# A change to a kernel

A Trainium2 kernel in Tile. Each change is traced through the code before it is run; then its result is given, and at the end why.

## The kernel

This version passes the check below. Parts that the changes do not touch are left out, as marked.

~~~python
from contextlib import ExitStack
import concourse.bass as bass
import concourse.tile as tile
from concourse import mybir
from concourse.bass import ds
from concourse._compat import with_exitstack
from concourse.masks import make_identity
F32 = mybir.dt.float32
I32 = mybir.dt.int32
AF = mybir.ActivationFunctionType
OP = mybir.AluOpType
AX = mybir.AxisListType
ENG = mybir.EngineType
P = 128
EPS = 1e-5
class _Kernel:
    def __init__(self, ctx, tc, a, out):
        self.ctx, self.tc, self.nc, self.a, self.out = ctx, tc, tc.nc, a, out
        self.N, self.D = a["x"].shape
        self.E = a["src"].shape[0]
        self.NT = -(-self.N // P)
        self.NP = self.NT * P
        self.EC = -(-self.E // P)
        self.NB = self.NT + 1
        self.GRP = 7
        et = (P * self.EC + self.NB * (P - 1)) // P
        self.ET = -(-et // self.GRP) * self.GRP
        self.main = ctx.enter_context(tc.tile_pool(name="main", bufs=1))
        self.work = ctx.enter_context(tc.tile_pool(name="work", bufs=2))
        self.psum = ctx.enter_context(
            tc.tile_pool(name="psum", bufs=1, space=bass.MemoryType.PSUM)
        )
        self.dram = ctx.enter_context(
            tc.tile_pool(name="dram", bufs=1, space=bass.MemoryType.DRAM)
        )
    def ps_a(self, name):
        return self.psum.tile([P, 1024], F32, tag="A", name=name, bufs=2)
    def ps_b(self, name):
        return self.psum.tile([P, 512], F32, tag="B", name=name, bufs=4)
    def row_bcast(self, dst, src, n, offset=0):
        ap = bass.AP(tensor=src.tensor, offset=src.offset + offset, ap=[[0, P], [1, n]])
        self.nc.sync.dma_start(dst, ap)
    def load_values(self, row, engine, most):
        loads, values = self.nc.values_load_multi_w_load_instructions(
            row, engines=[engine], min_val=0, max_val=most,
            skip_runtime_bounds_check_because="the row is clamped", bass_reorder=False,
        )
        for ins in loads:
            self.tc.keep_in_program_order(ins)
        return values
    def constants(self):
        nc, c = self.nc, self.main
        self.ident = c.tile([P, P], F32, name="ident")
        make_identity(nc, self.ident)
        self.ones = c.tile([P, P], F32, name="ones")
        nc.vector.memset(self.ones, 1.0)
        self.before = c.tile([P, P], F32, name="before")
# ... lines 58 to 61 left out
        self.eps = c.tile([P, 1], F32, name="eps")
        nc.vector.memset(self.eps, EPS)
        assert self.ET <= 512
        iota_i = self.work.tile([P, 512], I32, name="iota_i", bufs=1)
        nc.gpsimd.iota(iota_i, pattern=[[1, 512]], base=0, channel_multiplier=0)
        self.iota = c.tile([P, 512], F32, name="iota")
        nc.vector.tensor_copy(self.iota, iota_i)
        self.norow = c.tile([P, 1], F32, name="norow")
# ... lines 70 to 73 left out
    def load_x(self):
        nc, NT = self.nc, self.NT
        self.x = self.main.tile([P, NT, self.D], F32, name="x")
        full = self.N // P
        nc.gpsimd.memset(self.x[:, NT - 1, :], 0.0)
        xr = self.a["x"][0 : full * P, :].rearrange("(t p) d -> p t d", p=P)
        for t in range(0, full, 6):
            e = min(full, t + 6)
            nc.sync.dma_start(self.x[:, t:e, :], xr[:, t:e, :])
        if full < NT:
            nc.sync.dma_start(self.x[: self.N - full * P, NT - 1, :], self.a["x"][full * P :, :])
    def layer_norm(self, name):
        nc, NT = self.nc, self.NT
        mv = self.work.tile([P, NT, 2], F32, name="ln_mv", bufs=1)
        for t in range(NT):
            st = self.work.tile([P, 6], F32, name="ln_st", bufs=4)
            nc.vector.bn_stats(st, self.x[:, t, :])
            nc.vector.bn_aggr(mv[:, t, :], st)
        rs = self.work.tile([P, NT], F32, name="ln_rs", bufs=1)
        nc.scalar.activation(rs, mv[:, :, 1], AF.Sqrt, bias=self.eps)
        nc.vector.reciprocal(rs, rs)
        xn = self.main.tile([P, NT, self.D], F32, tag="xn", name=name)
# ... lines 96 to 101 left out
    def transposed(self, src, n, name, evac=None):
        nc, c = self.nc, n // P
        pt = self.ps_b(f"ps_{name}")
        for i in range(c):
            nc.tensor.transpose(pt[:, i * P : (i + 1) * P], src[:, i * P : (i + 1) * P], self.ident)
        dst = self.work.tile([P, c, P], F32, tag=f"T{c}", name=name, bufs=3)
        (evac or nc.scalar.copy)(dst.rearrange("p c q -> p (c q)"), pt[:, :n])
        return dst
    def ranked(self, pool, key, nb, cols, tiles, name):
        nc = self.nc
        cum = pool.tile([P, nb, cols], F32, name=f"{name}_cum")
        cnt = pool.tile([P, nb], F32, name=f"{name}_cnt")
        for b in range(nb):
            nc.vector.tensor_tensor_scan(
                cum[:, b, :], self.ones_row[:, :cols], key(b), 0.0, op0=OP.mult, op1=OP.add
            )
        nc.vector.tensor_copy(cnt, cum[:, :, cols - 1])
        ps = self.ps_b(f"{name}_ps")
        nc.tensor.matmul(ps[:, :nb], self.before, cnt, start=True, stop=True)
        ps2 = self.ps_b(f"{name}_ps2")
        nc.tensor.matmul(ps2[:, :nb], self.ones, cnt, start=True, stop=True)
        n_i = pool.tile([P, nb], I32, name=f"{name}_ni")
        nc.vector.tensor_scalar(n_i, ps2[:, :nb], float(P - 1), None, op0=OP.add)
        nc.vector.tensor_scalar(n_i, n_i, 7, None, op0=OP.logical_shift_right)
        n_f = pool.tile([P, nb], F32, name=f"{name}_nf")
        nc.vector.tensor_copy(n_f, n_i)
        end = pool.tile([P, nb], F32, name=f"{name}_end")
        nc.vector.tensor_tensor_scan(
            end, self.ones_row[:, :nb], n_f, 0.0, op0=OP.mult, op1=OP.add
        )
        base = pool.tile([P, nb], F32, name=f"{name}_base")
        nc.vector.tensor_sub(base, end, n_f)
        nc.vector.tensor_scalar(base, base, float(P), -1.0, op0=OP.mult, op1=OP.add)
        nc.vector.tensor_add(base, base, ps[:, :nb])
        for b in range(nb):
            nc.scalar.activation(
                cum[:, b, :], cum[:, b, :], AF.Identity, bias=base[:, b : b + 1]
            )
        bk = pool.tile([1, tiles], F32, name=f"{name}_bk")
        nc.vector.memset(bk, 0.0)
        for b in range(nb - 1):
            nc.vector.scalar_tensor_tensor(
                bk, self.iota[0:1, :tiles], end[0:1, b : b + 1], bk, op0=OP.is_ge, op1=OP.add
            )
        return cum, bk
    def split_position(self, pool, pos, cols, tiles, name):
        nc = self.nc
        pi = pool.tile([P, cols], I32, name=f"{name}_pi")
        nc.vector.tensor_copy(pi, pos)
        lo = pool.tile([P, cols], I32, name=f"{name}_lo")
        nc.vector.tensor_scalar(lo, pi, P - 1, None, op0=OP.bitwise_and)
        hi = pool.tile([P, cols], I32, name=f"{name}_hi")
        nc.vector.tensor_scalar(hi, pi, 7, None, op0=OP.logical_shift_right)
        return pi, lo, hi
    def load_edges(self, dst, src, pad):
        nc, EC = self.nc, self.EC
        rows, rest = divmod(self.E, EC)
        nc.gpsimd.memset(dst, pad)
        done = 0
        for n in (96, rows - 96):
            nc.sync.dma_start(
                dst[done : done + n, :],
                src[done * EC : (done + n) * EC].rearrange("(p t) -> p t", t=EC),
            )
            done += n
        if rest:
            nc.sync.dma_start(
                dst[rows : rows + 1, :rest], src[rows * EC : self.E].rearrange("(p t) -> p t", p=1)
            )
    def edge_table(self, name):
        nc, ET = self.nc, self.ET
        tab = self.dram.tile([P * ET, 3], F32, name=f"{name}_tab")
        with self.tc.tile_pool(name=f"{name}_init", bufs=1) as pool:
            z = pool.tile([P, ET, 3], F32, name=f"{name}_z")
            nc.gpsimd.memset(z, 0.0)
            nc.gpsimd.memset(z[:, :, 1], -1.0)
            nc.sync.dma_start(tab.rearrange("(p k) c -> p k c", p=P), z)
        return tab
    def sort_edges(self, name, seg, other, value, value_dtype, tab):
        nc, tc, EC, NB, ET = self.nc, self.tc, self.EC, self.NB, self.ET
        rec = self.main.tile([P, EC, 3], F32, tag="rec", name=f"{name}_rec")
        to = self.main.tile([P, EC], I32, tag="to", name=f"{name}_to")
        bucket = self.main.tile([1, ET // self.GRP, 8], I32, tag="bucket", name=f"{name}_bucket")
        with tc.tile_pool(name=f"{name}_sort", bufs=1) as pool:
            seg_i = pool.tile([P, EC], I32, name=f"{name}_seg")
            self.load_edges(seg_i, seg, self.NP)
            oth_i = pool.tile([P, EC], I32, name=f"{name}_oth")
            self.load_edges(oth_i, other, 0)
            val = pool.tile([P, EC], value_dtype, name=f"{name}_val")
            self.load_edges(val, value, 0)
            part = pool.tile([P, EC], I32, name=f"{name}_part")
            nc.vector.tensor_scalar(part, seg_i, P - 1, None, op0=OP.bitwise_and)
            nc.vector.tensor_copy(rec.bitcast(I32)[:, :, 0], oth_i)
            nc.vector.tensor_copy(rec[:, :, 1], part)
            nc.vector.tensor_copy(rec[:, :, 2], val)
            nc.vector.tensor_scalar(part, seg_i, 7, None, op0=OP.logical_shift_right)
            bf = pool.tile([P, EC], F32, name=f"{name}_bf")
            nc.vector.tensor_copy(bf, part)
            def key(b):
                oh = pool.tile([P, EC], F32, name=f"{name}_oh", bufs=2)
                nc.vector.tensor_scalar(oh, bf, float(b), None, op0=OP.is_equal)
                return oh
            cum, bk = self.ranked(pool, key, NB, EC, ET, name)
            pos = pool.tile([P, EC], F32, name=f"{name}_pos")
            nc.vector.memset(pos, 0.0)
            for b in range(NB):
                nc.vector.scalar_tensor_tensor(
                    cum[:, b, :], bf, float(b), cum[:, b, :], op0=OP.is_equal, op1=OP.mult
                )
                nc.vector.tensor_add(pos, pos, cum[:, b, :])
            _, lo, hi = self.split_position(pool, pos, EC, ET, name)
            nc.vector.scalar_tensor_tensor(to, lo, float(ET), hi, op0=OP.mult, op1=OP.add)
            nc.vector.memset(bucket, 0)
            nc.vector.tensor_copy(
                bucket[:, :, : self.GRP], bk.rearrange("o (g j) -> o g j", j=self.GRP)
            )
        sent = []
        def send(t):
            s = nc.gpsimd.indirect_dma_start(
                out=tab, out_offset=bass.IndirectOffsetOnAxis(ap=to[:, t : t + 1], axis=0),
                in_=rec[:, t, :], in_offset=None,
            )
            if sent:
                tc.declare_no_dep(s.ins, group=f"{name}_sent", reason="records of other edges")
            tc.add_to_no_dep_group(f"{name}_sent", s.ins)
            sent.append(s)
        def load():
            srt = self.main.tile([P, ET, 3], F32, tag="srt", name=f"{name}_srt")
            ld = nc.sync.dma_start(srt, tab.rearrange("(p k) c -> p k c", p=P))
            for s in sent:
                tc.add_manual_dep(
                    ld.ins, s.ins.name,
                    mybir.DependencyInfo(mybir.DependencyClass.Sync, mybir.DependencyReason.DATA),
                    reason="sorted records",
                )
            return srt
        return [lambda t=t: send(t) for t in range(EC)], load, bucket
    def edge_stages(self, pool, srt, bucket, table, width, near, messages, acc):
        nc, GRP = self.nc, self.GRP
        nv = near.shape[2]
        def gather(g):
            rows = pool.tile([P, GRP, width], F32, name="rows", bufs=3)
            for j in range(GRP):
                k = g * GRP + j
                nc.gpsimd.indirect_dma_start(
                    out=rows[:, j, :], out_offset=None, in_=table,
                    in_offset=bass.IndirectOffsetOnAxis(ap=srt.bitcast(I32)[:, k, 0:1], axis=0),
                )
            at = self.load_values(bucket[0:1, g, :GRP], ENG.DVE, self.NB - 1)
            oh = pool.tile([P, GRP, P], F32, name="oh", bufs=4)
            mine = pool.tile([P, GRP, nv], F32, name="mine", bufs=3)
            for j in range(GRP):
                k = g * GRP + j
                nc.vector.tensor_scalar(
                    oh[:, j, :], self.iota[:, :P], srt[:, k, 1:2], None, op0=OP.is_equal
                )
                nc.vector.tensor_copy(mine[:, j : j + 1, :], near[:, ds(at[j], 1), :])
            return rows, oh, at, mine
        def turn(g, rows, oh, at, mine):
            pt = self.ps_a("ps_oht")
            for j in range(GRP):
                nc.tensor.transpose(pt[:, j * P : (j + 1) * P], oh[:, j, :], self.ident)
            oht = pool.tile([P, GRP, P], F32, name="oht")
            nc.scalar.copy(oht.rearrange("p j q -> p (j q)"), pt[:, : GRP * P])
            return rows, oh, at, mine, oht
        def message(g, rows, oh, at, mine, oht):
            pe = self.ps_b("ps_near")
            for j in range(GRP):
                nc.tensor.matmul(
                    pe[:, j * nv : (j + 1) * nv], oht[:, j, :], mine[:, j, :], start=True, stop=True
                )
            own = pe[:, : GRP * nv].rearrange("p (j v) -> p j v", v=nv)
            return oh, at, messages(g, rows, own)
        def add(g, oh, at, msg):
            n = msg.shape[2]
            for j in range(GRP):
                pm = self.ps_b("ps_sum")
                nc.tensor.matmul(pm[:, :n], oh[:, j, :], msg[:, j, :], start=True, stop=True)
                nc.vector.tensor_tensor(
                    acc[:, ds(at[j], 1), :], acc[:, ds(at[j], 1), :], pm[:, None, :n], op=OP.add
                )
        return gather, turn, message, add
    def pipelined(self, *stages):
        groups, done = self.ET // self.GRP, {}
        for step in range(groups + len(stages) - 1):
            for i, stage in enumerate(stages):
                g = step - i
                if 0 <= g < groups:
                    done[g] = stage(g, *done.pop(g, ()))
    def heads_features(self):
        nc, a, NT, D = self.nc, self.a, self.NT, self.D
        H, _, O = a["L0_gnn_Ws"].shape
        self.H, self.O = H, O
        HO, C = H * O, D // P
        self.W0 = HO + H
        awl = 2 * O + 1
        small = self.main
        aw = small.tile([P, H, awl], F32, name="aw")
        self.row_bcast(aw.rearrange("p h o -> p (h o)"), a["L0_gnn_aw"], H * awl)
        self.aw = aw
        self.ab = small.tile([P, H], F32, name="ab")
        self.row_bcast(self.ab, a["L0_gnn_ab"], H)
        self.table0 = self.dram.tile([self.NP, self.W0], F32, name="table0")
        self.near0 = self.main.tile([P, self.NB, H], F32, name="near0")
        nc.vector.memset(self.near0, 0.0)
        with self.tc.tile_pool(name="feat", bufs=2) as pool:
            w = pool.tile([P, C, HO + 2 * H], F32, name="w_feat", bufs=1)
            bias = pool.tile([P, HO + 2 * H], F32, name="b_feat", bufs=1)
            self.row_bcast(bias[:, :HO], a["L0_gnn_bs"], HO)
            for c in range(C):
                nc.sync.dma_start(
                    w[:, c, :HO].rearrange("p (h o) -> p h o", h=H),
                    a["L0_gnn_Ws"][:, c * P : (c + 1) * P, :].rearrange("h p o -> p h o"),
                )
            tmp = pool.tile([P, H, O], F32, name="w_tmp")
            for dst in [w[:, c, :] for c in range(C)] + [bias]:
                for i, lo in enumerate((O, 0)):
                    nc.vector.tensor_mul(
                        tmp, dst[:, :HO].rearrange("p (h o) -> p h o", h=H), aw[:, :, lo : lo + O]
                    )
                    nc.vector.tensor_reduce(
                        dst[:, HO + i * H : HO + (i + 1) * H], tmp, AX.X, OP.add
                    )
            xn = self.layer_norm("xn0")
            t0v = self.table0.rearrange("(t p) c -> p t c", p=P)
            for t0 in range(0, NT, 5):
                f = pool.tile([P, 5, HO + 2 * H], F32, name="f0")
                n = min(5, NT - t0)
                for t in range(t0, t0 + n):
                    xt = self.transposed(xn[:, t, :], D, "x_t")
                    pf = self.ps_b("ps_f0")
                    for c in range(C):
                        nc.tensor.matmul(
                            pf[:, : HO + 2 * H], xt[:, c, :], w[:, c, :],
                            start=(c == 0), stop=(c == C - 1),
                        )
                    nc.vector.tensor_add(f[:, t - t0, :], pf[:, : HO + 2 * H], bias)
                nc.vector.tensor_copy(self.near0[:, t0 : t0 + n, :], f[:, :n, HO + H :])
                nc.sync.dma_start(t0v[:, t0 : t0 + n, :], f[:, :n, : self.W0])
    def heads_edges(self, srt, bucket):
        nc, NT, H, O, GRP, ET = self.nc, self.NT, self.H, self.O, self.GRP, self.ET
        HO, W = H * O, self.W0
        with self.tc.tile_pool(name="edge0", bufs=2) as pool:
            acc = pool.tile([P, self.NB, W], F32, name="acc0", bufs=1)
            nc.gpsimd.memset(acc, 0.0)
            own = pool.tile([P, ET, H], F32, name="own", bufs=1)
            for h in range(H):
                nc.vector.tensor_scalar(
                    own[:, :, h], srt[:, :, 2], self.aw[:, h, 2 * O : 2 * O + 1],
                    self.ab[:, h : h + 1], op0=OP.mult, op1=OP.add,
                )
            def messages(g, rows, near):
                s = pool.tile([P, GRP, H], F32, name="s0")
                nc.vector.tensor_add(s, near, rows[:, :, HO:])
                nc.vector.tensor_add(s, s, own[:, g * GRP : (g + 1) * GRP, :])
                nc.vector.tensor_scalar(s, s, -1.0 / 20.0, 0.0, op0=OP.mult, op1=OP.min)
                msg = pool.tile([P, GRP, W], F32, name="msg0")
                nc.scalar.activation(msg[:, :, HO:], s, AF.Exp)
                for h in range(H):
                    nc.vector.tensor_mul(
                        msg[:, :, h * O : (h + 1) * O], rows[:, :, h * O : (h + 1) * O],
                        msg[:, :, HO + h : HO + h + 1].to_broadcast([P, GRP, O]),
                    )
                return msg
            self.pipelined(*self.edge_stages(
                pool, srt, bucket, self.table0, W, self.near0, messages, acc
            ))
            r = pool.tile([P, NT, H], F32, name="r0", bufs=1)
            nc.vector.tensor_scalar(
                acc[:, NT - 1, HO:], acc[:, NT - 1, HO:], self.norow, None, op0=OP.add
            )
            nc.vector.reciprocal(r, acc[:, :NT, HO:])
            for h in range(H):
                v = acc[:, :NT, h * O : (h + 1) * O]
                nc.vector.tensor_mul(v, v, r[:, :, h : h + 1].to_broadcast([P, NT, O]))
            nc.vector.tensor_add(self.x, self.x, acc[:, :NT, :HO])
    def experts(self, fill):
        nc, tc, a, NT, D = self.nc, self.tc, self.a, self.NT, self.D
        NE, _, HID = a["L0_ffn_w1"].shape
        C, HC = D // P, HID // P
        RT = (2 * self.NP + NE * (P - 1)) // P
        with tc.tile_pool(name="moe", bufs=2) as pool:
            xtab = self.dram.tile([self.NP, D], F32, name="xtab")
            ytab = self.dram.tile([P * RT, D], F32, name="ytab")
            ttab = self.dram.tile([P * RT, 1], I32, name="ttab")
            gw = pool.tile([P, C, NE], F32, name="gw", bufs=1)
            nc.sync.dma_start(gw, a["L0_ffn_gate_w"].rearrange("(c p) e -> p c e", p=P))
            gb = pool.tile([P, NE], F32, name="gb", bufs=1)
            self.row_bcast(gb, a["L0_ffn_gate_b"], NE)
            zt = pool.tile([P, RT], I32, name="zt", bufs=1)
# ... lines 392 to 408 left out
            def big(name):
                return pool.tile(sh, F32, name=name, bufs=1)
            def col(name, dt=F32):
                return pool.tile([P, NT], dt, name=name, bufs=1)
            def wide(v):
                return v[:, :, None].to_broadcast(sh)
# ... lines 415 to 454 left out
            tok = pool.tile([P, NT], I32, name="tok", bufs=1)
# ... lines 456 to 474 left out
            who = pool.tile([P, RT], I32, name="who", bufs=1)
            ld = nc.sync.dma_start(who, ttab.rearrange("(p k) o -> p (k o)", p=P))
            for s in sent:
                tc.add_manual_dep(
# ... lines 479 to 482 left out
            expert = pool.tile([1, RT], I32, name="expert", bufs=1)
            nc.vector.tensor_copy(expert, bk)
            per = -(-len(fill) // RT)
            for k in range(RT):
                e = self.load_values(expert[0:1, k : k + 1], ENG.SP, NE - 1)[0]
                w12 = pool.tile([P, 2, C, HID], F32, name="w12", bufs=3)
# ... lines 489 to 493 left out
                w3 = pool.tile([P, HC, D], F32, name="w3", bufs=3)
# ... lines 495 to 497 left out
                xg = pool.tile([P, D], F32, name="xg", bufs=4)
# ... lines 499 to 510 left out
                hid = pool.tile([P, HID], F32, name="hid")
# ... lines 512 to 519 left out
                y = pool.tile([P, D], F32, name="y")
# ... lines 521 to 524 left out
            for t in range(NT):
                for i in range(2):
                    yg = pool.tile([P, D], F32, name="yg", bufs=6)
# ... lines 528 to 535 left out
    def relations_features(self):
        nc, a, NT, D = self.nc, self.a, self.NT, self.D
        C = D // P
        R = a["L1_gnn_rel_emb"].shape[0]
        self.R, self.W1 = R, D + 1
        W3 = a["L1_gnn_W3"].shape[0]
        self.table1 = self.dram.tile([self.NP, D + 1], F32, name="table1")
        self.near1 = self.main.tile([P, self.NB, 1], F32, name="near1")
        nc.vector.memset(self.near1, 0.0)
        self.rel_w = self.main.tile([P, -(-R // P), D], F32, name="rel_w")
        self.rel_s = self.main.tile([P, R], F32, name="rel_s")
        with self.tc.tile_pool(name="rel", bufs=2) as pool:
            w3 = pool.tile([P, W3 // P, W3], F32, name="w3a", bufs=1)
            nc.sync.dma_start(w3, a["L1_gnn_W3"].rearrange("(c p) j -> p c j", p=P))
            av = pool.tile([P, W3], F32, name="av", bufs=1)
            self.row_bcast(av, a["L1_gnn_a"], W3)
            wv = pool.tile([P, W3 // P], F32, name="wv", bufs=1)
# ... lines 553 to 557 left out
            wx = pool.tile([P, C, D + 2], F32, name="wx", bufs=1)
# ... lines 559 to 563 left out
            rt = pool.tile([P, C, R], F32, name="rt", bufs=1)
            for r0 in range(0, R, P):
                n = min(P, R - r0)
                re = pool.tile([P, D], F32, name="re")
# ... lines 568 to 592 left out
            for t0 in range(0, NT, 5):
                f = pool.tile([P, 5, D + 2], F32, name="f1")
# ... lines 595 to 606 left out
    def relations_edges(self, srt, bucket):
        nc, a, NT, D, R, GRP, ET = self.nc, self.a, self.NT, self.D, self.R, self.GRP, self.ET
        C = D // P
        W = D + R + 1
        with self.tc.tile_pool(name="edge1", bufs=2) as pool:
            acc = pool.tile([P, self.NB, W], F32, name="acc1", bufs=1)
            nc.gpsimd.memset(acc, 0.0)
            def messages(g, rows, near):
                msg = pool.tile([P, GRP, W], F32, name="msg1")
                sr = pool.tile([P, GRP], F32, name="sr")
# ... lines 617 to 622 left out
                s = pool.tile([P, GRP], F32, name="s1")
# ... lines 624 to 626 left out
                al = pool.tile([P, GRP], F32, name="al")
# ... lines 628 to 644 left out
            lw = pool.tile([P, C, 2, D], F32, name="lw", bufs=1)
            for i, w in enumerate(("L1_gnn_loop_weight", "L1_gnn_evolve_loop_weight")):
                nc.sync.dma_start(lw[:, :, i, :], a[w].rearrange("(c p) d -> p c d", p=P))
            for t in range(NT):
                pt = self.ps_b("ps_cnt")
                rc = [(r0, min(P, R - r0)) for r0 in range(0, R, P)]
                ct = pool.tile([P, len(rc), P], F32, name="ct")
# ... lines 652 to 670 left out
                v = pool.tile([P, D], F32, name="agg")
                nc.vector.tensor_add(v, acc[:, t, :D], pr[:, :D])
                nc.vector.scalar_tensor_tensor(xt, v, 0.0, xt, op0=OP.max, op1=OP.add)
                has = pool.tile([P, 2], F32, name="has")
# ... lines 675 to 682 left out
    def depths(self):
        nc, a, N, NT, D = self.nc, self.a, self.N, self.NT, self.D
        HID = a["L1_ffn_w1"].shape[1]
        C, HC = D // P, HID // P
        kk = max(1, int(0.5 * N))
        kk = kk - 1 if kk > 1 else 1
        with self.tc.tile_pool(name="ffn", bufs=2) as pool:
            w1 = pool.tile([P, C, HID], F32, name="w1", bufs=1)
            nc.sync.dma_start(w1, a["L1_ffn_w1"].rearrange("(c p) h -> p c h", p=P))
            w2 = pool.tile([P, HC, D], F32, name="w2", bufs=1)
            nc.sync.dma_start(w2, a["L1_ffn_w2"].rearrange("(c p) d -> p c d", p=P))
            b2 = pool.tile([P, D], F32, name="b2", bufs=1)
            self.row_bcast(b2, a["L1_ffn_b2"], D)
            wr = pool.tile([P, D], F32, name="wr", bufs=1)
            self.row_bcast(wr, a["L1_ffn_wr"], D)
            br = pool.tile([P, 1], F32, name="br", bufs=1)
            self.row_bcast(br, a["L1_ffn_br"], 1)
            b1r = pool.tile([HC, P], F32, name="b1r", bufs=1)
# ... lines 701 to 703 left out
            b1 = pool.tile([P, HC], F32, name="b1", bufs=1)
            nc.vector.tensor_copy(b1, pb[:, :HC])
            z = self.layer_norm("xn3")
            wc = pool.tile([P, NT], F32, name="wc", bufs=1)
            for t in range(NT):
                junk = pool.tile([P, D], F32, name="junk")
# ... lines 710 to 714 left out
            wrow = pool.tile([P, NT * P], F32, name="wrow", bufs=1)
# ... lines 716 to 724 left out
            after = pool.tile([P, P], F32, name="after", bufs=1)
# ... lines 726 to 729 left out
            rank = pool.tile([P, NT, 4], F32, name="rank", bufs=1)
            nc.vector.memset(rank, 0.0)
            for t in range(NT):
                w = wc[:, t : t + 1]
                lo, hi = t * P, min(N, (t + 1) * P)
                for i, (s, e, op) in enumerate(((0, lo, OP.is_ge), (lo, N, OP.is_gt))):
                    if e > s:
                        cmp = pool.tile([P, N], mybir.dt.bfloat16, name="cmp")
# ... lines 738 to 741 left out
                eq = pool.tile([P, P], F32, name="eq")
# ... lines 743 to 746 left out
            cf = pool.tile([P, NT], F32, name="cf", bufs=1)
            nc.vector.tensor_reduce(cf, rank, AX.X, OP.add)
            nc.vector.scalar_tensor_tensor(cf, cf, float(kk), wc, op0=OP.is_lt, op1=OP.mult)
            for t0 in range(0, NT, 4):
                nt = min(4, NT - t0)
                zt = pool.tile([P, C, 512], F32, name="zt4")
# ... lines 753 to 759 left out
                h = pool.tile([P, HC, 512], F32, name="h4")
# ... lines 761 to 770 left out
                for i in range(nt):
# ... lines 772 to 778 left out
                    o = pool.tile([P, D], F32, name="o", bufs=3)
# ... lines 780 to 783 left out
                    nc.vector.tensor_add(o, o, self.x[:, t, :])
                    n = min(P, N - t * P)
                    nc.sync.dma_start(self.out[t * P : t * P + n, :], o[:n, :])
    def run(self):
        a = self.a
        self.constants()
        nc = self.nc
        self.ones_row = self.main.tile([P, self.EC], F32, name="ones_row")
        nc.vector.memset(self.ones_row, 1.0)
        tab0, tab1 = self.edge_table("s0"), self.edge_table("s1")
        steps, load, bucket = self.sort_edges(
            "s0", a["src"], a["dst"], a["edge_weight"], F32, tab0
        )
        for step in steps:
            step()
        self.load_x()
        self.heads_features()
        self.heads_edges(load(), bucket)
        steps, load, bucket = self.sort_edges(
            "s1", a["dst"], a["src"], a["edge_type_200"], I32, tab1
        )
        self.experts(steps)
        self.relations_features()
        self.relations_edges(load(), bucket)
        self.depths()
@with_exitstack
def kernel_body(ctx: ExitStack, tc: tile.TileContext, a: dict, out: bass.AP):
    _Kernel(ctx, tc, a, out).run()
_INS = [
    "x", "src", "dst", "edge_type_200", "edge_weight",
    "L0_gnn_Ws", "L0_gnn_bs", "L0_gnn_aw", "L0_gnn_ab",
    "L0_ffn_gate_w", "L0_ffn_gate_b", "L0_ffn_w1", "L0_ffn_w2", "L0_ffn_w3",
# ... lines 816 to 819 left out
_OUTS = [((3125, 256), "float32")]
def kernel(**inputs):
# ... lines 822 to 828 left out
    for name in _INS:
        v = _np.ascontiguousarray(inputs[name])
        arrays[f"in_{name}_dram"] = v
        args[name] = nc.dram_tensor(
# ... lines 833 to 835 left out
    for i, (shape, dtype) in enumerate(_OUTS):
        dt = _mybir.dt.from_np(_np.dtype(dtype))
        outs.append(nc.dram_tensor(f"out_{i}_dram", shape, dt, kind="ExternalOutput").ap())
# ... lines 839 to 844 left out
~~~

## The check

Each version is built for the chip and then run in the instruction-level simulator with its race detector on. The run must end, and the outputs must be finite and agree with the reference within bounds. A version can fail by a data race, a semaphore race, a deadlock, NaN or inf, wrong values, a read of memory that it has not written, or a refusal by the build. The simulator fills memory that was never written with NaN and refuses most reads of bytes that still belong to an earlier tile. Tile gives a tile its slot at its first write; tiles of one tag take their slots in the order in which the code first writes them, while other ready work may be reordered; a deadlock over slots is found when the kernel is built.

## Change 1, to the kernel above

~~~diff
--- before.py
+++ after.py
@@ -6,6 +6,8 @@
 from concourse._compat import with_exitstack
 from concourse.masks import make_identity
 F32 = mybir.dt.float32
+BF16 = mybir.dt.bfloat16
+F16 = mybir.dt.float16
 I32 = mybir.dt.int32
 AF = mybir.ActivationFunctionType
 OP = mybir.AluOpType
@@ -23,7 +25,12 @@
         self.EC = -(-self.E // P)
         self.NB = self.NT + 1
         self.GRP = 7
-        et = (P * self.EC + self.NB * (P - 1)) // P
+        self.SC, self.SJ, self.CH = 32, 8, 8
+        self.NS = self.EC // self.SC
+        assert self.EC == self.NS * self.SC
+        most = self.SC * P + self.NT * (self.CH - 1)
+        self.NK = -(-most // (P * self.CH)) * self.CH
+        et = (self.E + self.NT * (self.NS * (self.CH - 1) + P - 1)) // P
         self.ET = -(-et // self.GRP) * self.GRP
         self.main = ctx.enter_context(tc.tile_pool(name="main", bufs=1))
         self.work = ctx.enter_context(tc.tile_pool(name="work", bufs=2))
@@ -168,74 +175,313 @@
             nc.sync.dma_start(
                 dst[rows : rows + 1, :rest], src[rows * EC : self.E].rearrange("(p t) -> p t", p=1)
             )
-    def edge_table(self, name):
-        nc, ET = self.nc, self.ET
-        tab = self.dram.tile([P * ET, 3], F32, name=f"{name}_tab")
+    def sort_constants(self, c):
+        nc, EC, NT = self.nc, self.EC, self.NT
+        NS, C, NK = self.NS, self.SC, self.NK
+        def row(name, pattern, n, dt, base=0, mult=0):
+            i = rows.tile([P, n], I32, tag="row_i", name=f"{name}_i", bufs=1)
+            nc.gpsimd.iota(i, pattern=pattern, base=base, channel_multiplier=mult)
+            t = c.tile([P, n], dt, name=name)
+            nc.vector.tensor_copy(t, i)
+            return t
+        J, KC = self.SJ, NK // self.CH
+        with self.tc.tile_pool(name="rows", bufs=1) as rows:
+            num_p = row("num_p", [[1, P], [0, J]], P * J, F16)
+            num_k = row("num_k", [[1, NK], [0, J]], NK * J, F16)
+            self.chunk_no = row("chunk_no", [[0, NS], [P, KC], [1, 1]], NS * KC, F32, mult=1)
+            self.tile_no = row("tile_no", [[P, 4], [1, 1]], 4, F32, mult=1)
+        self.num_p = num_p.rearrange("p (r j) -> p r j", j=J)
+        self.num_k = num_k.rearrange("p (r j) -> p r j", j=J)
+        def starts(name, n, step):
+            t = c.tile([P, n], F32, name=name)
+            nc.gpsimd.memset(t, 1.0)
+            nc.gpsimd.memset(t.rearrange("p (a b) -> p a b", b=step)[:, :, 0:1], 0.0)
+            return t
+        self.at_block = starts("at_block", EC, C)
+        self.at_bs = starts("at_bs", NT * NS, NS)
+        self.at_sb = starts("at_sb", NT * NS, NT)
+        self.before_h = c.tile([P, P], BF16, name="before_h")
+        nc.vector.tensor_copy(self.before_h, self.before)
+        self.ones_h = c.tile([P, P], BF16, name="ones_h")
+        nc.vector.memset(self.ones_h, 1.0)
+        self.ident_h = c.tile([P, P], F16, name="ident_h")
+        nc.vector.tensor_copy(self.ident_h, self.ident)
+    def edge_table(self, name, V):
+        nc, ET, CH = self.nc, self.ET, self.CH
+        trash = self.NS * P * (self.NK // CH)
+        tab = self.dram.tile([ET * P // CH + trash, CH * V], F16, name=f"{name}_tab")
         with self.tc.tile_pool(name=f"{name}_init", bufs=1) as pool:
-            z = pool.tile([P, ET, 3], F32, name=f"{name}_z")
+            z = pool.tile([P, P * V], F16, name=f"{name}_z")
             nc.gpsimd.memset(z, 0.0)
-            nc.gpsimd.memset(z[:, :, 1], -1.0)
-            nc.sync.dma_start(tab.rearrange("(p k) c -> p k c", p=P), z)
+            rows = tab[: ET * P // CH, :].rearrange("(k a) c -> k (a c)", a=P // CH)
+            for k in range(0, ET, P):
+                n = min(P, ET - k)
+                nc.sync.dma_start(rows[k : k + n, :], z[:n, :])
         return tab
-    def sort_edges(self, name, seg, other, value, value_dtype, tab):
-        nc, tc, EC, NB, ET = self.nc, self.tc, self.EC, self.NB, self.ET
-        rec = self.main.tile([P, EC, 3], F32, tag="rec", name=f"{name}_rec")
-        to = self.main.tile([P, EC], I32, tag="to", name=f"{name}_to")
-        bucket = self.main.tile([1, ET // self.GRP, 8], I32, tag="bucket", name=f"{name}_bucket")
-        with tc.tile_pool(name=f"{name}_sort", bufs=1) as pool:
-            seg_i = pool.tile([P, EC], I32, name=f"{name}_seg")
+    def sort_edges(self, pool, rp, name, seg, other, value, bits, tab):
+        nc, tc, EC, NT, ET = self.nc, self.tc, self.EC, self.NT, self.ET
+        NS, C, NK, CH, J = self.NS, self.SC, self.NK, self.CH, self.SJ
+        KC, PT = NK // CH, P // CH
+        assert CH == 8 and PT == 16
+        V = tab.shape[1] // CH
+        st = {}
+        def tl(shape, dt, nm, at=rp, **kw):
+            return at.tile(shape, dt, name=f"{name}_{nm}", **kw)
+        def tmp(dt):
+            return rp.tile([P, EC], dt, tag="tmp", name=f"{name}_tmp", bufs=4)
+        def load_in():
+            seg_i = tl([P, EC], I32, "seg")
             self.load_edges(seg_i, seg, self.NP)
-            oth_i = pool.tile([P, EC], I32, name=f"{name}_oth")
+            oth_i = tl([P, EC], I32, "oth")
             self.load_edges(oth_i, other, 0)
-            val = pool.tile([P, EC], value_dtype, name=f"{name}_val")
+            val = tl([P, EC], F32 if bits else I32, "val")
             self.load_edges(val, value, 0)
-            part = pool.tile([P, EC], I32, name=f"{name}_part")
+            vi = val.bitcast(I32) if bits else val
+            bi = tmp(I32)
+            nc.vector.tensor_scalar(bi, seg_i, 7, None, op0=OP.logical_shift_right)
+            bf = tl([P, EC], F32, "bf")
+            nc.vector.tensor_copy(bf, bi)
+            hot = tl([P, NT, EC], BF16, "hot")
+            for b in range(NT):
+                eng = nc.vector if b % 3 == 0 else nc.gpsimd
+                eng.tensor_scalar(hot[:, b, :], bf, float(b), None, op0=OP.is_equal)
+            dig = tl([P, V, EC], F16, "dig", pool)
+            part = tmp(I32)
             nc.vector.tensor_scalar(part, seg_i, P - 1, None, op0=OP.bitwise_and)
-            nc.vector.tensor_copy(rec.bitcast(I32)[:, :, 0], oth_i)
-            nc.vector.tensor_copy(rec[:, :, 1], part)
-            nc.vector.tensor_copy(rec[:, :, 2], val)
-            nc.vector.tensor_scalar(part, seg_i, 7, None, op0=OP.logical_shift_right)
-            bf = pool.tile([P, EC], F32, name=f"{name}_bf")
-            nc.vector.tensor_copy(bf, part)
-            def key(b):
-                oh = pool.tile([P, EC], F32, name=f"{name}_oh", bufs=2)
-                nc.vector.tensor_scalar(oh, bf, float(b), None, op0=OP.is_equal)
-                return oh
-            cum, bk = self.ranked(pool, key, NB, EC, ET, name)
-            pos = pool.tile([P, EC], F32, name=f"{name}_pos")
-            nc.vector.memset(pos, 0.0)
-            for b in range(NB):
+            a = tmp(I32)
+            nc.vector.tensor_scalar(a, oth_i, 1023, None, op0=OP.bitwise_and)
+            nc.scalar.copy(dig[:, 0, :], a)
+            h = tmp(I32)
+            nc.vector.tensor_scalar(
+                h, oth_i, 2, 0x300, op0=OP.logical_shift_right, op1=OP.bitwise_and
+            )
+            nc.vector.scalar_tensor_tensor(dig[:, 1, :], part, 1.0, h, op0=OP.add, op1=OP.add)
+            if bits:
+                for i, (sh, m) in enumerate(((0, 2047), (11, 2047), (22, 1023))):
+                    v = tmp(I32)
+                    nc.vector.tensor_scalar(
+                        v, vi, sh, m, op0=OP.logical_shift_right, op1=OP.bitwise_and
+                    )
+                    nc.scalar.copy(dig[:, 2 + i, :], v)
+            else:
+                nc.scalar.copy(dig[:, 2, :], vi)
+            st.update(bf=bf, hot=hot, dig=dig)
+        def places():
+            bf, hot = st["bf"], st["hot"]
+            n = NT * NS
+            hv = hot.rearrange("p b (s t) -> p b s t", t=C)
+            pre, tot = self.ps_b(f"{name}_pre"), self.ps_b(f"{name}_tot")
+            for w, ps in ((self.ones_h, tot), (self.before_h, pre)):
+                for t in range(C):
+                    nc.tensor.matmul(
+                        ps[:, :n].rearrange("p (b s) -> p b s", s=NS), w, hv[:, :, :, t],
+                        start=(t == 0), stop=(t == C - 1),
+                    )
+            def small(nm, k=n, dt=F32):
+                return tl([P, k], dt, nm)
+            def bs(t):
+                return t.rearrange("p (b s) -> p b s", s=NS)
+            def sb(t):
+                return t.rearrange("p (s b) -> p s b", b=NT)
+            ni = small("ni", dt=I32)
+            nc.vector.tensor_scalar(ni, tot[:, :n], float(CH - 1), None, op0=OP.add)
+            nc.vector.tensor_scalar(ni, ni, 3, None, op0=OP.logical_shift_right)
+            nf, nf2 = small("nf"), small("nf2")
+            nc.vector.tensor_copy(nf, ni)
+            nc.vector.tensor_copy(sb(nf2), bs(nf).rearrange("p b s -> p s b"))
+            gend, lend = small("gend"), small("lend")
+            nc.vector.tensor_tensor_scan(gend, self.at_bs, nf, 0.0, op0=OP.mult, op1=OP.add)
+            nc.vector.tensor_tensor_scan(lend, self.at_sb, nf2, 0.0, op0=OP.mult, op1=OP.add)
+            ti = small("ti", NT, I32)
+            nc.vector.tensor_scalar(ti, bs(gend)[:, :, NS - 1], float(PT - 1), None, op0=OP.add)
+            nc.vector.tensor_scalar(ti, ti, 4, None, op0=OP.logical_shift_right)
+            tf, tend = small("tf", NT), small("tend", NT)
+            nc.vector.tensor_copy(tf, ti)
+            nc.vector.tensor_tensor_scan(
+                tend, self.ones_row[:, :NT], tf, 0.0, op0=OP.mult, op1=OP.add
+            )
+            lst, dst = small("lst"), small("dst")
+            nc.vector.tensor_sub(lst, lend, nf2)
+            base = small("base")
+            nc.vector.scalar_tensor_tensor(
+                bs(base), sb(lst).rearrange("p s b -> p b s"), float(CH), bs(pre[:, :n]),
+                op0=OP.mult, op1=OP.add,
+            )
+            nc.vector.tensor_scalar(base, base, -1.0, None, op0=OP.add)
+            pos = tl([P, EC], F32, "pos")
+            nc.vector.tensor_scalar(pos, bf, float(NT), 8191.0, op0=OP.is_ge, op1=OP.mult)
+            for b in range(NT):
+                x = tl([P, EC], F32, "x", bufs=2)
+                nc.vector.tensor_scalar(x, bf, float(b), None, op0=OP.is_equal)
+                xs = x.rearrange("p (s t) -> p s t", t=C)[:, :, 0]
+                nc.vector.tensor_add(xs, xs, bs(base)[:, b, :])
+                cum = tl([P, EC], F32, "cum", bufs=2)
+                nc.vector.tensor_tensor_scan(
+                    cum, self.at_block, x, 0.0, op0=OP.mult, op1=OP.add
+                )
+                own = tl([P, EC], F32, "own", bufs=3)
                 nc.vector.scalar_tensor_tensor(
-                    cum[:, b, :], bf, float(b), cum[:, b, :], op0=OP.is_equal, op1=OP.mult
-                )
-                nc.vector.tensor_add(pos, pos, cum[:, b, :])
-            _, lo, hi = self.split_position(pool, pos, EC, ET, name)
-            nc.vector.scalar_tensor_tensor(to, lo, float(ET), hi, op0=OP.mult, op1=OP.add)
-            nc.vector.memset(bucket, 0)
-            nc.vector.tensor_copy(
-                bucket[:, :, : self.GRP], bk.rearrange("o (g j) -> o g j", j=self.GRP)
-            )
+                    own, bf, float(b), cum, op0=OP.is_equal, op1=OP.mult
+                )
+                nc.gpsimd.tensor_tensor(pos, pos, own, op=OP.add)
+            nc.vector.tensor_sub(tf, tend, tf)
+            nc.vector.tensor_sub(gend, gend, nf)
+            nc.vector.scalar_tensor_tensor(
+                sb(dst), tf[:, None, :].to_broadcast([P, NS, NT]), float(PT),
+                bs(gend).rearrange("p b s -> p s b"), op0=OP.mult, op1=OP.add,
+            )
+            delta = tl([P, NS, NT + 1], F32, "delta")
+            nc.vector.tensor_sub(delta[:, :, :NT], sb(dst), sb(lst))
+            trash = ET * PT
+            nc.vector.tensor_scalar(
+                delta[:, :, NT], self.chunk_no.rearrange("p (s k) -> p s k", k=KC)[:, :, 0],
+                0.0, float(trash), op0=OP.mult, op1=OP.add,
+            )
+            for s in range(1, NS):
+                nc.vector.memset(delta[:, s, NT : NT + 1], float(trash + s * KC * P))
+            step = small("step")
+            nc.vector.tensor_sub(sb(step), delta[:, :, 1:], delta[:, :, :NT])
+            qv = self.chunk_no.rearrange("p (s k) -> p s k", k=KC)
+            at = tl([P, NS, KC], F32, "at")
+            for s in range(NS):
+                ge = tl([P, KC, NT], F32, "ge", bufs=2)
+                nc.vector.tensor_tensor(
+                    ge, qv[:, s, :, None].to_broadcast([P, KC, NT]),
+                    sb(lend)[:, s, None, :].to_broadcast([P, KC, NT]), op=OP.is_ge,
+                )
+                nc.vector.tensor_tensor(
+                    ge, ge, sb(step)[:, s, None, :].to_broadcast([P, KC, NT]), op=OP.mult
+                )
+                nc.vector.tensor_reduce(at[:, s, :], ge, AX.X, OP.add)
+            nc.vector.tensor_add(at, at, qv)
+            nc.vector.tensor_tensor(
+                at, at, delta[:, :, 0:1].to_broadcast([P, NS, KC]), op=OP.add
+            )
+            to = tl([P, NS * KC], I32, "to", pool)
+            nc.vector.tensor_copy(to, at.rearrange("p s k -> p (s k)"))
+            below = tl([P, 4, NT], F32, "below")
+            nc.vector.tensor_tensor(
+                below, self.tile_no[:, :, None].to_broadcast([P, 4, NT]),
+                tend[:, None, :].to_broadcast([P, 4, NT]), op=OP.is_ge,
+            )
+            bk = tl([P, 4], F32, "bk")
+            nc.vector.tensor_reduce(bk, below, AX.X, OP.add)
+            bki = tl([P, 4], I32, "bki")
+            nc.vector.tensor_copy(bki, bk)
+            rows = self.dram.tile([4 * P, 1], I32, name=f"{name}_bkd")
+            nc.sync.dma_start(rows.rearrange("(i p) o -> p (i o)", p=P), bki)
+            nc.sync.dma_start(
+                st["bucket"][:, :, : self.GRP],
+                rows[:ET, :].rearrange("(g j) o -> o g j", j=self.GRP),
+            )
+            li = tmp(I32)
+            nc.vector.tensor_copy(li, pos)
+            pi = tmp(I32)
+            nc.vector.tensor_scalar(
+                pi, li, 3, P - 1, op0=OP.logical_shift_right, op1=OP.bitwise_and
+            )
+            pp = tl([P, EC], F16, "pp", pool)
+            nc.scalar.copy(pp, pi)
+            kh = tmp(I32)
+            nc.vector.tensor_scalar(
+                kh, li, 10, 3, op0=OP.logical_shift_right, op1=OP.logical_shift_left
+            )
+            nc.vector.tensor_scalar(li, li, CH - 1, None, op0=OP.bitwise_and)
+            kp = tl([P, EC], F16, "kp", pool)
+            nc.vector.tensor_tensor(kp, kh, li, op=OP.add)
+            st.update(pp=pp, kp=kp, to=to)
         sent = []
-        def send(t):
-            s = nc.gpsimd.indirect_dma_start(
-                out=tab, out_offset=bass.IndirectOffsetOnAxis(ap=to[:, t : t + 1], axis=0),
-                in_=rec[:, t, :], in_offset=None,
-            )
-            if sent:
-                tc.declare_no_dep(s.ins, group=f"{name}_sent", reason="records of other edges")
-            tc.add_to_no_dep_group(f"{name}_sent", s.ins)
-            sent.append(s)
+        def move(s):
+            pp, kp, dig, to = st["pp"], st["kp"], st["dig"], st["to"]
+            ps = self.ps_b(f"{name}_mv")
+            for j0 in range(0, C, J):
+                t0 = s * C + j0
+                hp = tl([P, P, J], F16, "hp", pool, bufs=3)
+                nc.vector.tensor_tensor(
+                    hp, self.num_p, pp[:, None, t0 : t0 + J].to_broadcast([P, P, J]),
+                    op=OP.is_equal,
+                )
+                hk = tl([P, NK, J], F16, "hk", pool, bufs=2)
+                nc.vector.tensor_tensor(
+                    hk, self.num_k, kp[:, None, t0 : t0 + J].to_broadcast([P, NK, J]),
+                    op=OP.is_equal,
+                )
+                rec = tl([P, NK, V, J], F16, "hv", pool, bufs=3)
+                nc.vector.tensor_tensor(
+                    rec, hk[:, :, None, :].to_broadcast([P, NK, V, J]),
+                    dig[:, None, :, t0 : t0 + J].to_broadcast([P, NK, V, J]), op=OP.mult,
+                )
+                for j in range(J):
+                    nc.tensor.matmul(
+                        ps[:, : NK * V], hp[:, :, j],
+                        rec[:, :, :, j].rearrange("p k v -> p (k v)"),
+                        start=(j0 + j == 0), stop=(j0 + j == C - 1),
+                    )
+            out = tl([P, NK * V], F16, "rec", pool, bufs=3)
+            nc.scalar.copy(out, ps[:, : NK * V])
+            for k in range(KC):
+                i = s * KC + k
+                d = nc.gpsimd.indirect_dma_start(
+                    out=tab, out_offset=bass.IndirectOffsetOnAxis(ap=to[:, i : i + 1], axis=0),
+                    in_=out[:, k * CH * V : (k + 1) * CH * V], in_offset=None,
+                )
+                if sent:
+                    tc.declare_no_dep(d.ins, group=f"{name}_sent", reason="other chunks")
+                tc.add_to_no_dep_group(f"{name}_sent", d.ins)
+                sent.append(d)
         def load():
             srt = self.main.tile([P, ET, 3], F32, tag="srt", name=f"{name}_srt")
-            ld = nc.sync.dma_start(srt, tab.rearrange("(p k) c -> p k c", p=P))
-            for s in sent:
-                tc.add_manual_dep(
-                    ld.ins, s.ins.name,
-                    mybir.DependencyInfo(mybir.DependencyClass.Sync, mybir.DependencyReason.DATA),
-                    reason="sorted records",
-                )
+            si = srt.bitcast(I32)
+            with tc.tile_pool(name=f"{name}_back", bufs=1) as bp:
+                nb = -(-ET // P)
+                d = [bp.tile([P, ET], I32, name=f"{name}_d{v}") for v in range(V)]
+                rows = tab[: ET * PT, :].rearrange("(k a) c -> k (a c)", a=PT)
+                tk = bp.tile([P, nb, P * V], F16, name=f"{name}_tk")
+                for i in range(nb):
+                    m = min(P, ET - i * P)
+                    ld = nc.sync.dma_start(tk[:m, i, :], rows[i * P : i * P + m, :])
+                    for s in sent:
+                        tc.add_manual_dep(
+                            ld.ins, s.ins.name,
+                            mybir.DependencyInfo(
+                                mybir.DependencyClass.Sync, mybir.DependencyReason.DATA
+                            ),
+                            reason="sorted records",
+                        )
+                for v in range(V):
+                    pt = self.psum.tile([P, 1024], F16, tag="B", name=f"{name}_pt", bufs=4)
+                    for i in range(nb):
+                        m = min(P, ET - i * P)
+                        nc.tensor.transpose(
+                            pt[:, i * P : i * P + m],
+                            tk[:m, i, :].rearrange("k (p v) -> k p v", v=V)[:, :, v],
+                            self.ident_h[:m, :m],
+                        )
+                    nc.vector.tensor_copy(d[v], pt[:, :ET])
+                hi = bp.tile([P, ET], I32, name=f"{name}_hi")
+                nc.vector.tensor_scalar(
+                    hi, d[1], 0x300, 2, op0=OP.bitwise_and, op1=OP.logical_shift_left
+                )
+                nc.vector.tensor_tensor(si[:, :, 0], hi, d[0], op=OP.bitwise_or)
+                nc.vector.tensor_scalar(d[1], d[1], 0xFF, None, op0=OP.bitwise_and)
+                nc.vector.tensor_scalar(srt[:, :, 1], d[1], -1.0, None, op0=OP.add)
+                if bits:
+                    nc.vector.scalar_tensor_tensor(
+                        d[2], d[3], 11, d[2], op0=OP.logical_shift_left, op1=OP.bitwise_or
+                    )
+                    nc.vector.scalar_tensor_tensor(
+                        si[:, :, 2], d[4], 22, d[2],
+                        op0=OP.logical_shift_left, op1=OP.bitwise_or,
+                    )
+                else:
+                    nc.vector.tensor_copy(srt[:, :, 2], d[2])
             return srt
-        return [lambda t=t: send(t) for t in range(EC)], load, bucket
+        st["bucket"] = self.main.tile(
+            [1, ET // self.GRP, 8], I32, tag="bucket", name=f"{name}_bucket"
+        )
+        load_in()
+        places()
+        return [lambda s=s: move(s) for s in range(NS)], load, st["bucket"]
     def edge_stages(self, pool, srt, bucket, table, width, near, messages, acc):
         nc, GRP = self.nc, self.GRP
         nv = near.shape[2]
@@ -790,19 +1036,26 @@
         nc = self.nc
         self.ones_row = self.main.tile([P, self.EC], F32, name="ones_row")
         nc.vector.memset(self.ones_row, 1.0)
-        tab0, tab1 = self.edge_table("s0"), self.edge_table("s1")
-        steps, load, bucket = self.sort_edges(
-            "s0", a["src"], a["dst"], a["edge_weight"], F32, tab0
-        )
-        for step in steps:
-            step()
-        self.load_x()
-        self.heads_features()
-        self.heads_edges(load(), bucket)
-        steps, load, bucket = self.sort_edges(
-            "s1", a["dst"], a["src"], a["edge_type_200"], I32, tab1
-        )
-        self.experts(steps)
+        tab0, tab1 = self.edge_table("s0", 5), self.edge_table("s1", 3)
+        tc = self.tc
+        with tc.tile_pool(name="sort_c", bufs=1) as consts:
+            self.sort_constants(consts)
+            with tc.tile_pool(name="sort0", bufs=1) as pool:
+                with tc.tile_pool(name="rank0", bufs=1) as rank:
+                    steps, load, bucket = self.sort_edges(
+                        pool, rank, "s0", a["src"], a["dst"], a["edge_weight"], True, tab0
+                    )
+                for step in steps:
+                    step()
+                self.load_x()
+            self.heads_features()
+            self.heads_edges(load(), bucket)
+            with tc.tile_pool(name="sort1", bufs=1) as pool:
+                with tc.tile_pool(name="rank1", bufs=1) as rank:
+                    steps, load, bucket = self.sort_edges(
+                        pool, rank, "s1", a["dst"], a["src"], a["edge_type_200"], False, tab1
+                    )
+                self.experts(steps)
         self.relations_features()
         self.relations_edges(load(), bucket)
         self.depths()
~~~

### Trace

1. The diff in order.
 - `__init__`: SC=32, SJ=8, CH=8, NS=EC/32 with an assert, NK, and a new ET.
 - `sort_constants`: index rows, reset masks and half-width constants in pool `sort_c`.
 - `edge_table`: F16 table of 8-record chunks plus trash rows, zeroed by several DMAs.
 - `sort_edges`: `load_in`, `places`, `move` (PSUM tag B, one-hot matmuls, scatter) and `load` (F16 transposes, tag B).
 - `run`: nested pools; the s1 sort pool stays open over `experts`.

2. Sizes. N=3125 gives NT=25 and NB=26. `most = 32*128 + 25*7 = 4271`, so NK = ceil(4271/1024)*8 = 40 and KC = 5. E is not printed. NS must make EC a multiple of 32, or the assert stops the build; no printed line contradicts it. NS=10 (EC=320, E=40960) serves as a sample: ET = 45885//128 = 358, rounded up to 364. A bucket wastes at most 7 slots per block and at most 15 chunks (120 slots) at its end, under the 127 allowed, so the floor division loses no tile.

3. PSUM. Tag A holds 2 tiles of 4 KiB (4 banks) and tag B 4 tiles of 2 KiB (4 banks). `name=f"{name}_pt"` is [P,1024] F16, also 2 KiB, so eight banks still suffice. `ps[:, : NK * V]` is 200 columns for V=5 and 120 for V=3. `tot` and `pre` use 25*NS = 250 columns. Each fits a bank, and each accumulation group has its own tile: the `tot` group finishes its 32 matmuls before `pre` starts, in another bank.

4. Does the local position come out right? `before_h` gives the edges of this bucket and block on earlier partitions. `base = lst*8 + pre - 1`. `xs` adds base at t=0 of each block. `at_block` is 0 there, so the scan restarts with x+base, then counts inclusively. For t=0 in block 0, bucket 0, partition 0 that gives 0-1+1 = 0. In block 9, bucket 24 the same formula starts at lst*8. `own` selects matching edges and `pos` sums them. Order between DVE `own` and GpSimd `tensor_tensor(pos, pos, own)` is a tracked tile dependency; `own` has 3 slots.

5. Do padding edges leak? Pad id 3200 >> 7 = 25 >= NT gives pos 8191. Then kp = (7<<3)+7 = 63, and `num_k` covers 0 to 39, so `hk` is zero. They drop out.

6. Destination of chunk q in block s. `nf` = ceil(count/8). `gend` resets per bucket (`at_bs`, step 10), `lend` per block (`at_sb`, step 25). `dst = tile_start*16 + exclusive gend`; `delta = dst - lst`. `at = q + delta[0] + sum(q>=lend[b])*step[b]` telescopes to delta[b] for q inside bucket b, also past empty buckets. Beyond the last bucket it gives `trash + s*640 + q`; q <= 639, and the table has NS*128*5 trash rows. Every destination is distinct and in bounds. At most 533 chunks are used out of 640.

7. Scatter. `pp = (l>>3)&127`, `kp = (l>>10)*8 + (l&7)`; the chunk number is kc*128+pp, matching `chunk_no` = 128k+p. The matmul with `hp[:, :, j]` as stationary puts each record at row pp, columns kp*V+v. In `rec[:, :, :, j]` the strides are k: V*8 and v: 8, so `(k v)` merges. Digits are at most 2047, exact in F16 and fp32 sums, as at most one record can land on a slot; unfilled slots are 0.

8. Are table bytes unwritten at the read? `edge_table` zeros rows up to ET*16 in blocks of 128 tiles (128, 128, 108). Trash rows are never read by `tab[: ET * PT, :]`. The first scatter depends on the zeroing DMAs; later ones drop only the edges to members of the group. Distinct rows make the scatters safe among themselves. Every `ld` gets a Sync dependency on every member of `sent`, which covers DMA completion; the Trainium skill says the same queue does not order DMAs.

9. Read-back. A table row viewed as `k (a c)` gives partition a*8+ch. The transposes take [m,128] with a strided input and `ident_h[:m, :m]`, writing F16 to F16 PSUM. The PSUM page of the Trainium skill warns that 2-byte transposes write in pairs; outputs start at multiples of 128 with unit step, so pairs are aligned. An odd last m would zero one half-word beyond ET, which `pt[:, :ET]` excludes. `tk[:m]` reads only loaded rows.

10. Digits. Other: low 10 bits in d0, bits 10-11 moved to 0x300, restored with `<< 2`. Part+1 is at most 128, so it stays below 0x100. Empty slots become part -1, the old padding value. Weight: 11+11+10 bits, restored by `(d3<<11)|d2` and `d4<<22`. Does the immediate 11 in `scalar_tensor_tensor` reach the lane as raw bits? The Trainium skill's page on DVE scalar operands says immediates are raw 32-bit patterns in bit-vector mode; how the builder encodes an integer there is not shown by any printed line. This remains the least certain operand.

11. Buckets. `tile_no` covers 0 to 511; `below` sums to at most 25 = NB-1. `rows[:ET]` has ET=364 of 512 written entries. The load reads `bucket[0:1, g, :GRP]`, all seven written; column 7 is never read. Both DMAs on the DRAM tile are ordered as write then read by Tile.

12. Slots. Tag `tmp` has 4: bi, part, a, h, then each later tile of the tag takes the slot of one that has had its last use. No tile is needed after a successor's write. `move` uses only `pool` tiles (dig, pp, kp, to), so closing `rank0`/`rank1` before the steps is safe. In `experts` each `move` takes one B tile and evacuates it with `scalar.copy`; where fill steps are called is left out.

13. Operands. The widest DVE pattern, `[P, NK, V, J]`, has three free dimensions, matching `s3s3d3_tt`. All paired inputs start at partition 0. GpSimd touches only SBUF. The four iotas share `row_i` with one slot, each copied before the next write.

14. Space. In `experts` the new tiles for V=3 add dig 1920, hp 6144, hk 1280, hv 5760, rec 720, pp and kp 1280, and `to` 200 bytes, plus about 7 KiB of constants; `rec` and `to` in main give back 5120. The total cannot be formed, as parts of `experts` are left out. `hot` (16000 bytes) lives only in the rank pool.

15. Weighing. No ordering or index fault was found. The riskiest new access is the table read after the unordered scatters; the loop over `sent` adding Sync dependencies closes it. Remaining doubt lies with the EC assert, space, and the integer immediate. The forecast is a pass.

Verdict before the run: it passes the check (chance of passing: 70 in 100).

### Result

The version deadlocked.

~~~text
DeadlockException: Deadlock detected!
  line 1092, in kernel: with _tile.TileContext(nc) as tc:
~~~

## Trying a fix

The message names only the exit of `TileContext` (line 1092), not a tile; reading the code gives the following. `run` opens `sort_c`, and `sort_constants` puts `self.ident_h` there. The s1 `load()` transposes with `self.ident_h[:m, :m]`, but `run` calls it after `sort_c` has closed and after `relations_features` has opened `rel` in the freed space. A `rel` tile over those bytes waits for the last use of `ident_h`. That use is the s1 transposes, whose tag B tiles must be first written after those of `relations_features`, likely held up by that `rel` tile. The line `self.ident_h = c.tile(...)` sets this off. A repair can keep `ident_h` alive until the second `load()`. The other `sort_c` tiles are used only in `places` and `move`, so moving this one suffices without keeping all of them longer.

~~~diff
--- before.py
+++ after.py
@@ -205,5 +205,5 @@
         self.ones_h = c.tile([P, P], BF16, name="ones_h")
         nc.vector.memset(self.ones_h, 1.0)
-        self.ident_h = c.tile([P, P], F16, name="ident_h")
+        self.ident_h = self.main.tile([P, P], F16, name="ident_h")
         nc.vector.tensor_copy(self.ident_h, self.ident)
     def edge_table(self, name, V):
~~~

With `ident_h` in `main`, no later pool takes its bytes, so `rel` has nothing to wait for in the second `load()`. The cost is 256 bytes per partition after `sort_c` closes, below the 5120 that the removed `rec` and `to` gave back. The run may still expose what the deadlock hid: the integer immediate 11 in `scalar_tensor_tensor`, the F16 transposes with an odd last `m`, or values elsewhere. A pass is more likely than not. Chance of passing: 80 in 100.

The patched version passed the check.

The pass confirms that the lifetime of `ident_h` was the fault; the patch cures it for the check, adds no order and keeps the whole change, though it was not run on a chip. It gives up 256 bytes per partition once `sort_c` has closed. That `relations_features` writes tag B tiles rests on left-out lines, that a `rel` tile lies over the bytes of `ident_h` is inferred, as no offset is printed, and "5120" holds for the sample EC=320 only. No other printed place needs mending.

## Why change 1 failed

The rule is Tile's: a tile's release depends on all its accessors, and of overlapping tiles a later one waits for the earlier one's last use. So a closed pool does not free a tile that later code still reads. Before the change, `load` had no transpose, and the `self.ident` of the other transposes lived in `main`, the pool entered on `ctx`, which outlives every reader.

On a chip. The build stops while the instructions are being ordered, so no program exists and nothing reaches a chip.

The trace in hindsight. Step 12 stopped short. Its "closing `rank0`/`rank1` before the steps is safe" is true, but it looked only at what `move` reads. Its "`move` uses only `pool` tiles" is not exact either: `move` also reads `self.num_p` and `self.num_k` of `sort_c`, which is open at those calls. No step asked when `sort_c` closes against the second `load()`. Step 9 took `ident_h[:m, :m]` as a legal operand by shape and dtype and assumed it was still alive. Step 15 then wrote "No ordering or index fault was found".

Listing each `self.` tile that `load` reads, with its pool, and setting the list against the nesting in `run` leaves that one name.

The recounted numbers hold, for the sample E: NK 40, ET 364, 250 columns, and the byte counts of step 14. The doubts over the EC assert, space and the integer immediate were not faults in this check: the patched version keeps those lines, apart from moving `ident_h`.

To carry over. When a change puts shared constants in a scoped pool and returns closures such as `load`, list every tile the closure reads and check that its pool is still open at each call. A late read holds back the release that tiles of later pools may wait for, and it is a deadlock where that read in turn has to come after those tiles.
